# Gated linear recurrence block followed by a top-2 mixture-of-experts layer

A Trainium2 kernel in raw Bass, and a series of changes to it. Each change is traced through the code, then its result is given.

Eight groups of 512 tokens pass through a normalisation, three-term split matmuls on PE, sigmoid gates on ACT, a scan on DVE and a projection; Pool forms the gated residual. Each token is then routed to two of eight experts and its row is scattered to a DRAM area from which SP loads 256 rows for each full or half tile. Expert weights land raw in the two buffers `wraw`, and ACT, DVE and Pool split them into `SH` and `SL` for `layer1` and `layer2`. Eight early tiles of experts 0 and 1 run before the loop over all experts, whose trip counts sit in registers. Named semaphores order everything, and SBUF bytes are reused by closing the stacks `gone` and `mixing` before later buffers are allocated.

## The inputs

The reference program's inputs, by name, type and shape:

~~~text
L0_attn_x: float32 [4, 1024, 256]
L0_attn_rms_scale: float32 [256]
L0_attn_split_scale: float32 [256]
L0_attn_W_K: float32 [256, 512]
L0_attn_W_ugg: float32 [256, 1536]
L0_attn_W_out: float32 [512, 256]
L0_ffn_Wg: float32 [256, 8]
L0_ffn_bg: float32 [8]
L0_ffn_W1: float32 [8, 256, 1024]
L0_ffn_b1: float32 [8, 1024]
L0_ffn_W2: float32 [8, 1024, 256]
L0_ffn_b2: float32 [8, 256]
L0_c: float32 [4, 256]
L0_wmod: float32 [256, 1536]
~~~

## The kernel

This version passes the check below. Parts that the changes do not touch are left out, as marked.

~~~python
from contextlib import ExitStack
import concourse.bass as bass
from concourse import mybir
F32 = mybir.dt.float32
F32R = mybir.dt.float32r
BF16 = mybir.dt.bfloat16
I32 = mybir.dt.int32
ALU = mybir.AluOpType
ACT = mybir.ActivationFunctionType
AX = mybir.AxisListType.X
D = 256
H = 512
E = 8
FF = 1024
NF = FF // 128
T = 512
TE = 256
MW = 8
DW = D + MW
NG = 8
NB = 4
TOK = NG * T
CAP = TOK
MAGIC = 0x5F3759DF
NE0, NE = 5, 8
SPARE = E * CAP + E * 256
SENT = 16 * 8
KINDS = (("k_ready", 0), ("in_gated", 2), ("scanned", 1), ("o_gated", 3))
X_LOADED = ("x_loaded0", "x_loaded1", "x_loaded2")
SEMAPHORES = (
    "x_loaded0", "x_loaded1", "x_loaded2", "wk_loaded", "wugg_loaded", "wout_loaded", "wmod_loaded", "wmod2_loaded",
    "vec_loaded", "gate_loaded", "b2_loaded0", "b2_loaded1", "const_made", "iota_made", "vec_turned", "vec_copied", "c_sigmoid",
    "c_silu", "scale_made", "mod_made", "mod0_copied", "mod_copied", "mod_guarded", "mod_written", "mod_loaded0",
    "mod_loaded1", "mod_loaded2", "zero_made", "pads_zeroed", "w_high", "w_low", "wout_gated",
    "x_stats", "x_scaled", "h_ready", "h_squared", "rms_ready", "xn_ready", "xn_turned", "xn_high", "xn_low",
    "hx_ready", "main_done", "in_gated", "k_ready", "out_gated", "u_gated", "w_ready", "scanned",
    "o_gated", "projected", "x2_ready", "x2_stored0", "x2_stored1",
    "x2_summed", "x2_mean", "x2_squared", "x2_stats", "x2_scaled", "x2_scaled_last", "h2_ready", "h2_ready_last", "h2_turned", "h2t_copied", "logits_done",
    "chosen", "ranked", "ranks_read", "places_ready", "sent0", "sent4", "sent5", "sent6", "counted", "first_bound", "second_bound",
    "total_counted", "counts_ready", "gate_diff", "gate_sigmoid", "weights_ready", "pad_places", "pads_sent0",
    "pads_sent1", "few_ready", "pads_done", "meta_made", "meta_copied", "gb_loaded", "tick_pool", "tick_sp",
    "rows_raw", "raw_loaded0", "raw_loaded1", "split_high1", "split_high2", "split_low1", "split_low2", "rows_loaded",
    "rows_turned", "rows_high", "rows_low", "layer1_done", "gelu_done", "hidden_low", "layer2_done", "y_taken",
    "y_ready", "y_sent0", "y_sent1", "dve_a", "dve_b", "dve_c", "dve_d", "act_own", "pool_own",
)
def build(nc, x, rms, split, W_K, W_ugg, W_out, Wg, bg, W1, b1, W2, b2, c, wmod, out):
    x_rows = x.rearrange("b s d -> (b s) d")
    out_rows = out.rearrange("b s d -> (b s) d")
    Xd = nc.dram_tensor("disp_x", (SPARE + 128, DW), F32, kind="Internal").ap()
    Xm = Xd.rearrange("r (q c) -> (r q) c", c=MW)
    modd = nc.dram_tensor("mod_rows", (NB, 6 * D), F32, kind="Internal").ap()
    def rows(t, g):
        return t[g * T:(g + 1) * T, :].rearrange("(j p) d -> p j d", p=128)
    with ExitStack() as ctx:
        def sb(stack, name, shape, dt=F32):
            return stack.enter_context(nc.sbuf_tensor(name, shape, dt))
# ... lines 57 to 109 left out
        tp = [ctx.enter_context(nc.psum_tensor(f"tp{i}", [128, 512], F32)) for i in range(2)]
        mm = [ctx.enter_context(nc.psum_tensor(f"mm{i}", [128, 512], F32)) for i in range(4)]
        yb = [ctx.enter_context(nc.psum_tensor(f"yb{i}", [128, 512], F32)) for i in range(2)]
# ... lines 113 to 122 left out
        SH, SL = [None, None], [None, None]
        with ExitStack() as gone:
            sqj = sb(gone, "sqj", [128, 4, D])
            wo = sb(gone, "wo", [128, 4, D])
            wog[0] = sb(gone, "wog0", [128, 4, D])
            xb[2] = sb(gone, "xb2", [128, 4, D])
            hb[0] = sb(gone, "hb0", [128, 4, D])
            hb[1] = sb(gone, "hb1", [128, 4, D])
            xb[0] = sb(gone, "xb0", [128, 4, D])
            xnb = sb(gone, "xnb", [128, 4, D])
            xh[0] = sb(gone, "xh0", [128, 2, T], F32R)
            xl[0] = sb(gone, "xl0", [128, 2, T], F32R)
        SH[0] = sb(ctx, "SH0", [128, 4096], F32R)
        SL[0] = sb(ctx, "SL0", [128, 4096], F32R)
        xin = sb(ctx, "xin", [128, 2, DW])
        fh = sb(ctx, "fh", [128, 2, TE], F32R)
        fl = sb(ctx, "fl", [128, 2, TE], F32R)
        gbr = sb(ctx, "gbr", [128, 2, D])
        with ExitStack() as mixing:
            WH = sb(mixing, "WH", [128, 2, 2048], F32R)
            WL = sb(mixing, "WL", [128, 2, 2048], F32R)
            xh[1] = sb(mixing, "xh1", [128, 2, T], F32R)
            xl[1] = sb(mixing, "xl1", [128, 2, T], F32R)
            xb[1] = sb(mixing, "xb1", [128, 4, D])
            hb[2] = sb(mixing, "hb2", [128, 4, D])
            ob = sb(mixing, "ob", [128, T])
            og = sb(mixing, "og", [128, 2, T])
            sqk = sb(mixing, "sqk", [128, 4, D])
            wog[1] = sb(mixing, "wog1", [128, 4, D])
            hb[3] = sb(mixing, "hb3", [128, 4, D])
            kb = sb(mixing, "kb", [128, 4, T + 1])
            sgi = sb(mixing, "sgi", [128, 2, T])
            cy = sb(mixing, "cy", [128, 4])
        SH[1] = sb(ctx, "SH1", [128, 4096], F32R)
        SL[1] = sb(ctx, "SL1", [128, 4096], F32R)
        hl = sb(ctx, "hl", [128, NF, TE], F32R)
        hh = sb(ctx, "hh", [128, NF, TE], F32R)
        ysb = sb(ctx, "ysb", [128, 2, D])
        ytmp = sb(ctx, "ytmp", [128, 2, D])
        fr = sb(ctx, "fr", [128, 2, 128])
        x2f = x2b[:, :, :, :].rearrange("p a j d -> p (a j d)")
        b2b = x2f.rearrange("p (e d) -> p e d", e=E)
        modr = x2f[0:NB, 0:6 * D]
        mtmp = x2f[0:NB, 6 * D:8 * D].rearrange("p (a d) -> p a d", a=2)
        h2f = h2all[:, :, :].rearrange("p a d -> p (a d)")
        wmod_sb = h2f[:, 0:12 * D].rearrange("p (c n) -> p c n", c=2)
        zfill = h2all[:, 31, :]
        wraw = [wraw0[:, :], h2f[:, 0:4096]]
        wat = wraw[0].rearrange("p (c n) -> p c n", c=2)
# ... lines 172 to 180 left out
        S = {name: ctx.enter_context(nc.semaphore("s_" + name)) for name in SEMAPHORES}
        own = {"dve_a": 0, "dve_b": 0, "dve_c": 0, "act_own": 0, "pool_own": 0}
        def past(e, name, n):
            if n > 0:
                e.wait_ge(S[name], n)
        def bc(ap, j):
            return ap.unsqueeze(1).to_broadcast([128, j, ap.shape[-1]])
        def link(e, ins, name):
            own[name] += 1
            ins.then_inc(S[name], 1)
            e.wait_ge(S[name], own[name])
        def lk(e, ins, name):
            own[name] += 1
            n = own[name]
            ins.then_inc(S[name], 1)
            yield
            e.wait_ge(S[name], n)
        def weave(*chains):
            live = list(chains)
            while live:
                for chain in list(live):
                    if next(chain, "done") == "done":
                        live.remove(chain)
        def some(n, *chains):
            for _ in range(n):
                for chain in chains:
                    next(chain, None)
        def mod(b, n):
            return mb[:, b % 3, n * D:(n + 1) * D]
        def kinds_of(part):
            return slice(0, H) if part == 0 else slice(H, 4 * H)
        def routing(g):
            return tp[0 if g < NG - 2 else 1]
        def at_logits(g):
            return routing(g)[:, 0:4 * E]
        def at_places(g):
            return routing(g)[:, 128:128 + 4 * E]
        def at_base(g):
            return routing(g)[:, 160:160 + E]
        def at_totals():
            return tp[1][:, 256:256 + E]
        def early(i):
            return 0 if i < NE0 else 1
        def split_high(e, n, q):
            r = slice(q * 512, (q + 1) * 512)
            if q in (0, 4):
                e.wait_ge(S[f"raw_loaded{n % 2}"], 32 * (n // 2 + 1))
            done = S["split_high1" if q < 4 else "split_high2"]
            if q < 4 and n >= 2:
                e.tensor_copy(SH[n % 2][:, r], wraw[n % 2][:, r]).then_inc(done, 1)
            else:
                e.activation(SH[n % 2][:, r], wraw[n % 2][:, r], ACT.Copy).then_inc(done, 1)
        def split_low(e, n, q):
            r = slice(q * 512, (q + 1) * 512)
            e.wait_ge(S["split_high1" if q < 4 else "split_high2"], 4 * n + q % 4 + 1)
            e.tensor_tensor(SL[n % 2][:, r], wraw[n % 2][:, r], SH[n % 2][:, r].bitcast(F32), ALU.subtract)\
                .then_inc(S["split_low1" if q < 4 else "split_low2"], 1)
        def split_done(e, n):
            e.wait_ge(S["split_low1"], 4 * (n + 1))
            e.wait_ge(S["split_low2"], 4 * (n + 1))
        def counts_of(e):
            rs = [e.alloc_register(f"counts{h}") for h in range(2)]
            for h in range(2):
                e.reg_load(rs[h], kpk[0:1, h:h + 1])
            return rs
        def count_of(e, rs, n):
            k, half = (e.alloc_register(f"{name}{n}") for name in ("tiles", "half"))
            e.reg_alu(half, rs[n // (E // 2)], 5 * (n % (E // 2)), ALU.logical_shift_right)
            e.reg_alu(k, half, 1, ALU.logical_shift_right)
            e.reg_alu(k, k, 15, ALU.bitwise_and)
            e.reg_alu(half, half, 1, ALU.bitwise_and)
            return e.snap(k, min_val=1, max_val=CAP // TE - 1), half
        def more_tiles(e, rs, n, tile):
            k, half = count_of(e, rs, n)
            with e.If_ne(half, 0):
                tile(False, 1)
            with e.Fori(0, k):
                tile(False, 2)
        def tiles(e, rs, n, tile):
            tile(True, 2)
            more_tiles(e, rs, n, tile)
        def counter(e, engine, names):
            now = dict.fromkeys(names, 0)
            rl = {}
            def grow(name, by):
                if rl:
                    e.reg_add(rl[name], rl[name], by)
                else:
                    now[name] += by
            def due(name, by=0):
                if by:
                    grow(name, by)
                if rl:
                    e.wait_ge(S[name], rl[name])
                    if engine in ("pool", "sp"):
                        e.sem_inc(S["tick_" + engine], 1)
                elif now[name]:
                    e.wait_ge(S[name], now[name])
            def to_registers():
                for name in names:
                    r = e.alloc_register(f"{engine}_{name}")
                    e.reg_mov(r, now[name])
                    rl[name] = r
            return due, grow, to_registers
        def pads_put(e, n):
            for j in range(2):
                e.indirect_dma_start(out=Xm, out_offset=bass.IndirectOffsetOnAxis(ap=prei[:, j, n:n + 1], axis=0),
                                     in_=prem[:, j, :], in_offset=None).then_inc(S["pads_sent1" if n else "pads_sent0"], 16)
        def sp_program(e):
            def load_w1(n):
                raw = wraw[n % 2]
                e.dma_start(raw[:, 0:2048].rearrange("p (c n) -> p c n", c=2),
                            W1[n].rearrange("(c p) n -> p c n", p=128)).then_inc(S[f"raw_loaded{n % 2}"], 16)
            def load_w2(n):
                raw = wraw[n % 2]
                e.dma_start(raw[:, 2048:4096].rearrange("p (c n) -> p c n", c=NF),
                            W2[n].rearrange("(c p) n -> p c n", p=128)).then_inc(S[f"raw_loaded{n % 2}"], 16)
# ... lines 298 to 321 left out
            for n in range(E):
                e.dma_start(Xd[n * CAP:n * CAP + 128, :], zfill).then_inc(S["pads_zeroed"], 16)
            e.dma_start(Xd[SPARE:SPARE + 128, 0:D], zfill[:, 0:D]).then_inc(S["pads_zeroed"], 16)
            e.wait_ge(S["meta_made"], 4)
# ... lines 326 to 331 left out
            def store_x2(g):
                e.wait_ge(S["x2_ready"], g + 1)
                e.dma_start(rows(out_rows, g), x2b[:, g % 2, :, :]).then_inc(S[f"x2_stored{g % 2}"], 16)
            for g in range(NG):
# ... lines 336 to 338 left out
                if g + 3 < NG:
                    e.wait_ge(S["hx_ready"], g + 1)
                    e.dma_start(xb[g % 3][:, :, :], rows(x_rows, g + 3)).then_inc(S[X_LOADED[g % 3]], 16)
                if g == NG - 1:
# ... lines 343 to 350 left out
            def rows_at(n):
                e.reg_alu(r_at, r_pos, r_last, ALU.min)
                e.reg_add(r_at, r_at, n * CAP)
                e.reg_add(r_pos, r_pos, 128)
                return Xd[bass.ds(e.snap(r_at, min_val=0, max_val=E * CAP - 128), 128), :]
            def early_rows():
                e.reg_alu(r_at, r_pos, r_last, ALU.min)
                e.reg_alu(r_at, r_at, r_spare, ALU.max)
                e.reg_add(r_pos, r_pos, 128)
                return Xd[bass.ds(e.snap(r_at, min_val=0, max_val=SPARE), 128), :]
            def load(n):
                for j in range(2):
                    e.dma_start(xin[:, j, :], rows_at(n)).then_inc(S["rows_loaded"], 16)
            def early_load():
                for j in range(2):
                    e.dma_start(xin[:, j, :], early_rows()).then_inc(S["rows_loaded"], 16)
            def bound(q):
                e.reg_load(r_end, boundi[0:1, q:q + 1])
                e.reg_add(r_last, r_end, -128)
                e.reg_alu(r_spare, r_last, 31, ALU.arith_shift_right)
                e.reg_alu(r_spare, r_spare, SPARE, ALU.bitwise_and)
# ... lines 372 to 380 left out
            for i in range(1, NE):
# ... lines 382 to 386 left out
                    e.wait_ge(S["sent5"], SENT)
                    bound(1)
                if i == NE0:
                    e.reg_mov(r_late[0], r_pos)
                    bound(2)
                    e.reg_add(r_end, r_end, CAP)
                    e.reg_add(r_last, r_last, CAP)
                    e.reg_mov(r_pos, CAP)
                early_load()
                if i == 3:
                    split_done(e, 0)
                    load_w2(2)
                if i == 4:
                    e.wait_ge(S["x2_scaled"], NG)
                    e.wait_ge(S["x2_stored0"], 16 * (NG // 2))
                    e.wait_ge(S["x2_stored1"], 16 * (NG // 2))
                    e.dma_start(b2b[:, 1:E, :].rearrange("p e d -> p (e d)"),
                                b2[1:E, :].rearrange("e d -> (e d)").partition_broadcast(128)).then_inc(S["b2_loaded1"], 16)
            e.reg_alu(r_pos, r_pos, r_end, ALU.min)
            e.reg_add(r_late[1], r_pos, -CAP)
# ... lines 407 to 413 left out
            for n in range(E):
                if n == 1:
                    e.wait_ge(S["pads_done"], 1)
                if n:
                    e.reg_load(r_last, nmint[0:1, n:n + 1])
                    e.reg_mov(r_pos, r_late[1] if n == 1 else 0)
                def tile(first, parts):
                    due("rows_turned", 1)
                    due("meta_copied", 1)
                    load(n)
                    if parts == 1:
                        e.reg_add(r_pos, r_pos, -128)
                    if first and n + 1 < E:
                        split_done(e, n - 1)
                        load_w1(n + 1)
                if n:
                    tile(True, 2)
                more_tiles(e, ks, n, tile)
                if n and n + 2 < E:
                    split_done(e, n)
                    load_w2(n + 2)
            due("rows_turned", 1)
            due("meta_copied", 1)
            for j in range(2):
                e.dma_start(xin[:, j, :], Xd[0:128, :]).then_inc(S["rows_loaded"], 16)
        def pool_program(e):
            e.memset(ident[:, :], 0.0).then_inc(S["const_made"], 1)
            e.memset(upper[:, :], 1.0).then_inc(S["const_made"], 1)
            e.memset(ones[:, :], 1.0).then_inc(S["const_made"], 1)
# ... lines 443 to 459 left out
            for i in range(E // 2):
                e.memset(p32[:, :, i], float(32 ** i)).then_inc(S["iota_made"], 1)
            e.iota(ioi[:, 178:180], [[128, 2]], base=0, channel_multiplier=0).then_inc(S["iota_made"], 1)
            for i in range(3):
                e.memset(iof[:, 204 + i:205 + i], float((i + 1) * TE)).then_inc(S["iota_made"], 1)
            e.memset(bounds[:, 0:1], 0.0).then_inc(S["iota_made"], 1)
            e.memset(bounds[:, 6:7], float(CAP)).then_inc(S["iota_made"], 1)
            e.memset(prem[:, :, :], 0.0).then_inc(S["meta_made"], 1)
            e.wait_ge(S["meta_made"], 1)
# ... lines 469 to 486 left out
            def beside(g, hc):
                e.wait_ge(S["u_gated"], 4 * g + hc + 1)
# ... lines 489 to 500 left out
            def gate_wout(b):
                e.wait_ge(S["wout_loaded"], 16)
                e.wait_ge(S[f"mod_loaded{b % 3}"], 16 * (b // 3 + 1))
                past(e, "projected", 8 * (b - 1))
                e.tensor_tensor(wog[b % 2][:, :, :], wo[:, :, :], bc(mod(b, 2), 4), ALU.mult)\
                    .then_inc(S["wout_gated"], 1)
            def gate_h(g):
# ... lines 508 to 512 left out
                link(e, e.tensor_tensor(hg, hg, bc(mod(b, 2), 4), ALU.mult), "pool_own")
                e.tensor_tensor(hg, hg, xb[g % 3][:, :, :], ALU.add).then_inc(S["hx_ready"], 1)
            def ln2_modulate(g):
                b = g // 2
# ... lines 517 to 574 left out
            def add(j):
                e.indirect_dma_start(out=out_rows, out_offset=bass.IndirectOffsetOnAxis(ap=tokb[:, j:j + 1], axis=0),
                                     in_=ysb[:, j, :], in_offset=None, compute_op=ALU.add)\
                    .then_inc(S["y_sent1" if j else "y_sent0"], 16)
            def add_first():
                due("y_ready", 1)
                due("y_sent0")
                due("y_sent1")
                add(0)
            def add_second():
                due("y_sent0", 16)
                add(1)
                grow("y_sent1", 16)
# ... lines 588 to 616 left out
            for n in range(E):
                def tile(first, parts):
                    if first and n + 1 < E:
                        e.wait_ge(S["split_low1"], 4 * (n + 2))
                        e.wait_ge(S["split_low2"], 4 * (n + 1) + 1)
                        for q in range(5, 8):
                            split_low(e, n + 1, q)
                    add_first()
                    if parts == 2:
                        due("y_ready", 1)
                    gather()
                    if parts == 2:
                        add_second()
                    else:
                        grow("y_sent0", 16)
                if n:
                    tile(True, 2)
                more_tiles(e, ks, n, tile)
            due("gb_loaded", 32)
            due("y_sent0")
            due("y_sent1")
        def act_program(e):
            due, grow, to_registers = counter(e, "act", ("layer1_done", "layer2_done", "rows_turned", "rows_low"))
            def weights_high(part, k):
                cols = kinds_of(part)
                e.wait_ge(S[("wk_loaded", "wugg_loaded")[part]], 16)
                e.wait_ge(S["scale_made"], 1)
                e.activation(WH[:, k, cols], wat[:, k, cols], ACT.Copy, scale=sv[:, k:k + 1]).then_inc(S["w_high"], 1)
            def mod_rows(n):
                e.wait_ge(S["mod_made"], n + 3)
                e.activation(modr[:, n * 512:(n + 1) * 512], mm[n][0:NB, :], ACT.Copy).then_inc(S["mod_copied"], 1)
            def ln1_scale(g):
                e.wait_ge(S["x_stats"], g + 1)
# ... lines 650 to 661 left out
            def ln1_xn(g):
                e.wait_ge(S["rms_ready"], g + 1)
                past(e, "xn_turned", 2 * g)
                for j in range(4):
                    i = e.activation(xnb[:, j, :], hb[g % 4][:, j, :], ACT.Copy, scale=rin[:, g % 2, j:j + 1])
                i.then_inc(S["xn_ready"], 1)
            def xn_high(g):
                for k in range(2):
                    e.wait_ge(S["xn_turned"], 2 * g + k + 1)
                    past(e, "main_done", 16 * (g - 1))
                    e.activation(xh[g % 2][:, k, :], tp[k][:, :], ACT.Copy).then_inc(S["xn_high"], 1)
            def gates_in(g, hc):
                n = 4 * g + hc
# ... lines 675 to 677 left out
                e.wait_ge(S["main_done"], 4 * n + 1)
                e.activation(kb[:, hc, 1:T + 1], mm[0][:, :], ACT.Sigmoid).then_inc(S["k_ready"], 1)
                e.wait_ge(S["main_done"], 4 * n + 2)
                past(e, "u_gated", n - 1)
                e.activation(sgi[:, n % 2, :], mm[1][:, :], ACT.Sigmoid).then_inc(S["in_gated"], 1)
            def gate_out(g, hc):
                n = 4 * g + hc
                e.wait_ge(S["main_done"], 4 * n + 4)
                e.activation(mm[3][:, :], mm[3][:, :], ACT.Sigmoid).then_inc(S["out_gated"], 1)
            def ln2_square(g):
                e.wait_ge(S["x2_mean"], g + 1)
# ... lines 689 to 710 left out
            def h2t_copy(g):
                past(e, "logits_done", g)
                for k in range(2):
                    e.wait_ge(S["h2_turned"], 2 * g + k + 1)
                    e.activation(h2T[:, k, :], tp[k][:, :], ACT.Copy).then_inc(S["h2t_copied"], 1)
            def h2t_copy_half(g, half):
                past(e, "logits_done", g)
                e.wait_ge(S["h2_turned"], 2 * g + half + 1)
                e.activation(h2T[:, :, half * 256:(half + 1) * 256], tp[1][:, :].rearrange("p (k t) -> p k t", k=2), ACT.Copy)\
                    .then_inc(S["h2t_copied"], 1)
            def gate_sigmoid(g):
                e.wait_ge(S["gate_diff"], g + 1)
                past(e, "weights_ready", g)
                if g < NG - 2:
                    e.activation(sgw[:, :, :], exw[:, :, :], ACT.Sigmoid).then_inc(S["gate_sigmoid"], 1)
                else:
                    e.activation(sgw[:, :, :], exw[:, :, :], ACT.Tanh, scale=0.5).then_inc(S["gate_sigmoid"], 1)
            def high_rows():
                due("rows_turned", 1)
                e.activation(fh[:, :, :], rowsT, ACT.Copy).then_inc(S["rows_high"], 1)
                grow("rows_low", 1)
            e.wait_ge(S["const_made"], 4)
            e.activation(gl[:, :], zcol[:, :], ACT.Sigmoid)
            e.wait_ge(S["vec_turned"], 1)
            e.activation(vT[:, :], tp[0][:, 0:76], ACT.Copy).then_inc(S["vec_copied"], 1)
            e.wait_ge(S["vec_copied"], 1)
            e.activation(sgc[:, :], vT[:, 68:76], ACT.Sigmoid).then_inc(S["c_sigmoid"], 1)
            ln1_scale(0)
            weights_high(0, 0)
            weights_high(0, 1)
# ... lines 741 to 748 left out
            for g in range(NG):
# ... lines 750 to 753 left out
                if g == NG - 1:
                    e.wait_ge(S["projected"], 4 * (NG - 2))
                    e.wait_ge(S["hx_ready"], NG - 1)
                    for q in range(4, 8):
                        split_high(e, 0, q)
# ... lines 759 to 791 left out
                if g == NG - 2:
                    e.wait_ge(S["wout_gated"], NB)
                    for q in range(4):
                        split_high(e, 0, q)
            def gelu(n, f, parts):
                c_ = slice(0, 128 * parts)
                due("layer1_done", 1)
                due("layer2_done", 1)
                bias = vT[:, n * NF + f:n * NF + f + 1]
                e.activation(hh[:, f, c_], mm[f % 4][:, c_], ACT.Gelu_apprx_tanh, bias=bias)
                e.activation(mm[f % 4][:, c_], mm[f % 4][:, c_], ACT.Gelu_apprx_tanh, bias=bias)\
                    .then_inc(S["gelu_done"], 1)
            g = NG - 1
            e.wait_ge(S["x2_ready"], g)
            e.wait_ge(S["hx_ready"], NG)
            e.activation(gl[:, :], zcol[:, :], ACT.Gelu_apprx_tanh)
            h2t_copy_half(g - 1, 0)
# ... lines 809 to 832 left out
                        split_high(e, 1, 0)
                    if i == 3 and f in (2, 4, 6):
                        split_high(e, 1, f // 2)
                high_rows()
            e.wait_ge(S["counts_ready"], 2)
            ks = counts_of(e)
            to_registers()
            for n in range(E):
                def tile(first, parts):
                    if parts == 1:
                        due("rows_low")
                        e.activation(fr[:, :, :], rowsT[:, :, 0:128], ACT.Copy).then_inc(S["rows_raw"], 1)
                    for f in range(NF):
                        gelu(n, f, parts)
                        if first and n + 1 < E and f >= 4:
                            split_high(e, n + 1, f)
                    high_rows()
                if n:
                    tile(True, 2)
                more_tiles(e, ks, n, tile)
        def pe_program(e):
            due, grow, to_registers = counter(e, "pe", ("hidden_low", "y_taken", "rows_loaded", "rows_low", "rows_raw"))
            def main_part(g, hc, part):
                n = 4 * g + hc
                e.wait_ge(S["xn_low"], 2 * g + 2)
                e.wait_ge(S["w_low"], 4)
                if n == 0:
                    e.wait_ge(S["mod_copied"], 3)
                    e.wait_ge(S["mod0_copied"], 2)
                for q in range(2 * part, 2 * part + 2):
                    emptied, kind = KINDS[q]
                    past(e, emptied, n)
                    c0 = kind * H + hc * 128
                    for k in range(2):
                        for t, (a, b) in enumerate(((WH, xh), (WH, xl), (WL, xh))):
                            i = e.matmul(mm[q][:, :], a[:, k, c0:c0 + 128], b[g % 2][:, k, :],
                                         start=(k == 0 and t == 0), stop=(k == 1 and t == 2))
                    i.then_inc(S["main_done"], 1)
            def main(g, hc):
                main_part(g, hc, 0)
                main_part(g, hc, 1)
# ... lines 874 to 941 left out
            def turn():
                due("rows_loaded", 32)
                for k in range(2):
                    for j in range(2):
                        i = e.transpose(rowsT[:, k, j * 128:(j + 1) * 128], xin[:, j, k * 128:(k + 1) * 128], ident[:, :])
                i.then_inc(S["rows_turned"], 1)
            def layer1(n, f):
                w1h, w1l = (t[n % 2][:, 0:2048].rearrange("p (c n) -> p c n", c=2) for t in (SH, SL))
                if f >= 4:
                    due("hidden_low", 1)
                for k in range(2):
                    for t, (a, b) in enumerate(((w1h, fh), (w1h, fl), (w1l, fh))):
                        i = e.matmul(mm[f % 4][:, 0:TE], a[:, k, f * 128:(f + 1) * 128], b[:, k, :],
                                     start=(k == 0 and t == 0), stop=(k == 1 and t == 2))
                i.then_inc(S["layer1_done"], 1)
            def layer1_half(n, f):
                w1 = wraw[n % 2][:, 0:2048].rearrange("p (c n) -> p c n", c=2)
                if f >= 4:
                    due("hidden_low", 1)
                for k in range(2):
                    i = e.matmul(mm[f % 4][:, 0:128], w1[:, k, f * 128:(f + 1) * 128], fr[:, k, :], start=(k == 0), stop=(k == 1))
                i.then_inc(S["layer1_done"], 1)
            def layer2(n, f, parts):
                w2h, w2l = (t[n % 2][:, 2048:4096].rearrange("p (c n) -> p c n", c=NF) for t in (SH, SL))
                if f >= 4:
                    due("hidden_low", 1)
                for j in range(parts):
                    for t, (a, b) in enumerate(((hh, w2h), (hh, w2l), (hl, w2h))):
                        i = e.matmul(yb[0][:, j * D:(j + 1) * D], a[:, f, j * 128:(j + 1) * 128], b[:, f, :],
                                     start=(f == 0 and j == 0 and t == 0), stop=(f == NF - 1 and t == 2),
                                     skip_group_check=True)
                i.then_inc(S["layer2_done"], 1)
            e.wait_ge(S["const_made"], 6)
            e.wait_ge(S["vec_loaded"], 64)
# ... lines 976 to 1018 left out
            e.sem_inc(S["layer2_done"], NF)
            e.wait_ge(S["split_low1"], 4)
            for i in range(NE):
                n = early(i)
# ... lines 1023 to 1025 left out
                for f in range(NF):
# ... lines 1027 to 1035 left out
                    if i == 0 and f == 4:
                        e.wait_ge(S["split_low2"], 4)
                        e.wait_ge(S["x2_ready"], NG)
                    if i == 1 and f == 1:
# ... lines 1040 to 1055 left out
                    layer2(n, f, 2)
            e.wait_ge(S["counts_ready"], 2)
            ks = counts_of(e)
            to_registers()
            for n in range(E):
                if n:
                    split_done(e, n)
                def tile(first, parts):
                    due("rows_low", 1)
                    if parts == 1:
                        due("rows_raw", 1)
                    lag = 4 if parts == 2 else 6
                    for f in range(NF):
                        if parts == 2:
                            layer1(n, f)
                        else:
                            layer1_half(n, f)
                        if f == lag:
                            due("y_taken", 1)
                        if f >= lag:
                            layer2(n, f - lag, parts)
                    layer2(n, NF - lag, parts)
                    turn()
                    for f in range(NF - lag + 1, NF):
                        layer2(n, f, parts)
                if n:
                    tile(True, 2)
                more_tiles(e, ks, n, tile)
        def dve_program(e):
# ... lines 1085 to 1106 left out
            def ln1_stats(g):
                e.wait_ge(S[X_LOADED[g % 3]], 16 * (g // 3 + 1))
                yield from moments(xb[g % 3][:, :, :], 0, rsn[:, g % 2, :, :], "x_scaled", g - 1, "x_stats")
            def ln1_norm(g):
                e.wait_ge(S["h_squared"], g + 1)
                v, y, a, d = (nt[:, q, :] for q in range(4, 8))
                yield from lk(e, e.tensor_scalar(v, ss[:, g % 2, :], 1.0 / D, 1e-34, ALU.mult, ALU.max), "dve_a")
                yield from rsqrt(v, y, a)
                yield from lk(e, e.tensor_tensor(d, v, y, ALU.mult), "dve_a")
                yield from lk(e, e.tensor_scalar(d, d, 1e-8, None, ALU.add), "dve_a")
                past(e, "xn_ready", g - 1)
                e.reciprocal(rin[:, g % 2, :], d).then_inc(S["rms_ready"], 1)
            def weights_low(part, k):
                cols = kinds_of(part)
                e.wait_ge(S["w_high"], 2 * part + k + 1)
                e.scalar_tensor_tensor(WL[:, k, cols], wat[:, k, cols], sv[:, k:k + 1], WH[:, k, cols].bitcast(F32),
                                       ALU.mult, ALU.subtract).then_inc(S["w_low"], 1)
            def mod_guards():
                def guard(n, t, name):
# ... lines 1126 to 1136 left out
            def xn_low(g):
                for k in range(2):
                    e.wait_ge(S["xn_high"], 2 * g + k + 1)
                    e.tensor_tensor(xl[g % 2][:, k, :], tp[k][:, :], xh[g % 2][:, k, :].bitcast(F32), ALU.subtract)\
                        .then_inc(S["xn_low"], 1)
            def low_rows():
                due("rows_high", 1)
                e.tensor_tensor(fl[:, :, :], rowsT, fh[:, :, :].bitcast(F32), ALU.subtract).then_inc(S["rows_low"], 1)
            def columns():
                due("rows_loaded", 32)
                e.tensor_reduce(xm[:, :, :], xin[:, :, D:DW].unsqueeze(3), AX, ALU.max).then_inc(S["meta_copied"], 1)
            def recur(g, hc):
                n = 4 * g + hc
                e.wait_ge(S["in_gated"], n + 1)
                e.wait_ge(S["main_done"], 4 * n + 3)
                e.tensor_tensor(mm[2][:, :], mm[2][:, :], sgi[:, n % 2, :], ALU.mult).then_inc(S["u_gated"], 1)
                e.wait_ge(S["k_ready"], n + 1)
                e.wait_ge(S["u_gated"], n + 1)
                e.scalar_tensor_tensor(mm[2][:, :], kb[:, hc, 1:T + 1], 1.0, mm[2][:, :], ALU.subtract, ALU.mult)\
                    .then_inc(S["w_ready"], 1)
                e.wait_ge(S["w_ready"], n + 1)
                e.tensor_tensor_scan(ob[:, :], kb[:, hc, 0:T], mm[2][:, :], cy[:, hc:hc + 1] if g % 2 else 0.0,
                                     ALU.mult, ALU.add).then_inc(S["scanned"], 1)
                e.wait_ge(S["scanned"], n + 1)
                e.wait_ge(S["out_gated"], n + 1)
                past(e, "projected", n - 1)
                e.tensor_tensor(og[:, n % 2, :], ob[:, :], mm[3][:, :], ALU.mult).then_inc(S["o_gated"], 1)
                if g % 2 == 0:
                    link(e, e.tensor_copy(cy[:, hc:hc + 1], ob[:, T - 1:T]), "dve_a")
# ... lines 1166 to 1191 left out
                def wide(v):
                    return v.unsqueeze(2).to_broadcast([128, 4, E])
                def first(src, mx, to):
                    yield from lk(e, e.tensor_tensor(rt[:, 0, :, :], src, wide(mx), ALU.is_equal), "dve_b")
                    yield from lk(e, e.tensor_tensor(rt[:, 0, :, :], rt[:, 0, :, :], em8, ALU.mult), "dve_b")
                    yield from lk(e, e.tensor_reduce(rmin[:, :], rt[:, 0, :, :], AX, ALU.min), "dve_b")
                    yield from lk(e, e.tensor_tensor(to, em8, wide(rmin[:, :]), ALU.is_equal), "dve_b")
# ... lines 1199 to 1287 left out
            def counts():
                yield from lk(e, e.tensor_scalar(nf[:, 1, :], nf[:, 0, :], -128.0, None, ALU.add), "dve_a")
                e.tensor_scalar(nmint[:, :], nf[:, 1, :], 0.0, None, ALU.max).then_inc(S["counts_ready"], 1)
                yield
                yield from lk(e, e.tensor_reduce(kf3[:, 2:3], nf[:, 1, :], AX, ALU.min), "dve_a")
                e.tensor_scalar(few[:, :], kf3[:, 2:3], 0.0, None, ALU.is_lt).then_inc(S["few_ready"], 1)
                yield
            def tile_counts():
# ... lines 1296 to 1308 left out
            e.wait_ge(S["mod_made"], 1)
            e.tensor_scalar(mb[:, 0, D:2 * D], mm[3][:, 0:D], 1.0, None, ALU.add).then_inc(S["mod0_copied"], 1)
            e.wait_ge(S["mod_made"], 2)
            e.tensor_copy(mb[:, 0, 0:D], yb[0][:, 0:D]).then_inc(S["mod0_copied"], 1)
# ... lines 1313 to 1322 left out
            for g in range(NG):
                if g == 0:
                    mod_guards()
                    weave(ln1_stats(1))
                elif g + 2 < NG:
                    weave(ln1_stats(g + 2), ln1_norm(g + 1))
                elif g + 1 < NG:
                    weave(ln1_norm(g + 1))
                else:
                    e.wait_ge(S["x2_ready"], NG - 2)
                    for q in range(4):
                        split_low(e, 0, q)
                recur(g, 0)
                if g >= 1:
                    add_y(g - 1)
                if g >= 2:
                    weave(top2(g - 2))
                recur(g, 1)
                if g == 0:
                    weave(ln1_norm(1), ln1_stats(2))
# ... lines 1343 to 1357 left out
            def mark(ins):
                ins.then_inc(S["dve_d"], 1)
            def hidden(f, parts):
                w_ = slice(0, 128 * parts)
                due("gelu_done", 1)
                e.tensor_tensor(hl[:, f, w_], mm[f % 4][:, w_], hh[:, f, w_].bitcast(F32), ALU.subtract)\
                    .then_inc(S["hidden_low"], 1)
            def row_weights(f, end, following):
                if f in range(1, 6):
                    due("dve_d", 1)
                if f == 0:
                    mark(e.tensor_tensor(a, at, nom[:, :].unsqueeze(2).to_broadcast([128, 2, 2]), ALU.is_ge))
                if f == 1:
                    mark(e.scalar_tensor_tensor(b, at, end, a, ALU.is_lt, ALU.mult))
                if f == 2:
                    mark(e.tensor_tensor(c_, b, xm[:, :, 0:2], ALU.mult))
                if f == 3:
                    mark(e.tensor_reduce(wB[:, :], c_, AX, ALU.add))
                if f == 4:
                    mark(following())
                if f == 5:
                    mark(e.tensor_reduce(tokn[:, :], xm[:, :, 4].bitcast(I32).unsqueeze(2), AX, ALU.max))
            def result(b2row, parts, fresh):
                due("layer2_done", NF)
                e.tensor_tensor(ytmp[:, 0:parts, :], yb[0][:, 0:parts * D].rearrange("p (j d) -> p j d", j=parts),
                                bc(b2row, parts), ALU.add).then_inc(S["y_taken"], 1)
                due("y_taken", 1)
                for j in range(parts):
# ... lines 1386 to 1451 left out
            for n in range(E):
                if n == 1:
                    mark(e.tensor_tensor(nom[:, :], nom0, bounds[:, 9:10].to_broadcast([128, 2]), ALU.add))
                    due("dve_d", 1)
                elif n:
                    mark(e.tensor_scalar(nom[:, :], nom0, float(n * CAP), None, ALU.add))
                    due("dve_d", 1)
                def tile(first, parts):
                    for f in range(NF):
                        hidden(f, parts)
                        row_weights(f, float((n + 1) * CAP), lambda: e.tensor_scalar(nom[:, :], nom[:, :], float(128 * parts), None, ALU.add))
                        if first and n + 1 < E:
                            if f < 4:
                                split_high(e, n + 1, f)
                            if f in range(1, 6):
                                split_low(e, n + 1, f - 1)
                    due("dve_d", 1)
                    low_rows()
                    due("gb_loaded", 32)
                    columns()
                    result(b2b[:, n, :] if n else b2e[:, :], parts, False)
# ... lines 1473 to 1477 left out
        def _(e):
            sp_program(e)
        @block.gpsimd
        def _(e):
            pool_program(e)
        @block.scalar
        def _(e):
            act_program(e)
        @block.tensor
        def _(e):
            pe_program(e)
        @block.vector
        def _(e):
            dve_program(e)
INPUTS = ("L0_attn_x", "L0_attn_rms_scale", "L0_attn_split_scale", "L0_attn_W_K", "L0_attn_W_ugg", "L0_attn_W_out",
          "L0_ffn_Wg", "L0_ffn_bg", "L0_ffn_W1", "L0_ffn_b1", "L0_ffn_W2", "L0_ffn_b2", "L0_c", "L0_wmod")
def kernel(**inputs):
# ... lines 1495 to 1499 left out
    for name in INPUTS:
        a = np.ascontiguousarray(inputs[name])
        arrays["in_" + name] = a
        args.append(nc.dram_tensor("in_" + name, a.shape, mybir.dt.from_np(a.dtype), kind="ExternalInput").ap())
    out = nc.dram_tensor("out_x", (NB, TOK // NB, D), F32, kind="ExternalOutput").ap()
# ... lines 1505 to 1508 left out
~~~

## The check

Each version is built for the chip and then run in the instruction-level simulator with its race detector on. The run must end, and the outputs must be finite and agree with the reference within bounds. A version can fail by a data race (a PSUM bank conflict among them), a semaphore race, a deadlock, NaN or inf, wrong values, a read of memory that it has not written, or a refusal by the build. The simulator fills memory that was never written with NaN and refuses most reads of bytes that still belong to an earlier tile.

## Change 1, to the kernel above

~~~diff
--- before.py
+++ after.py
@@ -39,7 +39,7 @@
     "chosen", "ranked", "ranks_read", "places_ready", "sent0", "sent4", "sent5", "sent6", "counted", "first_bound", "second_bound",
     "total_counted", "counts_ready", "gate_diff", "gate_sigmoid", "weights_ready", "pad_places", "pads_sent0",
     "pads_sent1", "few_ready", "pads_done", "meta_made", "meta_copied", "gb_loaded", "tick_pool", "tick_sp",
-    "rows_raw", "raw_loaded0", "raw_loaded1", "split_high1", "split_high2", "split_low1", "split_low2", "rows_loaded",
+    "raw_loaded0", "raw_loaded1", "split_high1", "split_high2", "split_low1", "split_low2", "rows_loaded",
     "rows_turned", "rows_high", "rows_low", "layer1_done", "gelu_done", "hidden_low", "layer2_done", "y_taken",
     "y_ready", "y_sent0", "y_sent1", "dve_a", "dve_b", "dve_c", "dve_d", "act_own", "pool_own",
 )
@@ -159,7 +159,6 @@
         hh = sb(ctx, "hh", [128, NF, TE], F32R)
         ysb = sb(ctx, "ysb", [128, 2, D])
         ytmp = sb(ctx, "ytmp", [128, 2, D])
-        fr = sb(ctx, "fr", [128, 2, 128])
         x2f = x2b[:, :, :, :].rearrange("p a j d -> p (a j d)")
         b2b = x2f.rearrange("p (e d) -> p e d", e=E)
         modr = x2f[0:NB, 0:6 * D]
@@ -252,10 +251,10 @@
             return e.snap(k, min_val=1, max_val=CAP // TE - 1), half
         def more_tiles(e, rs, n, tile):
             k, half = count_of(e, rs, n)
+            with e.Fori(0, k):
+                tile(False, 2)
             with e.If_ne(half, 0):
                 tile(False, 1)
-            with e.Fori(0, k):
-                tile(False, 2)
         def tiles(e, rs, n, tile):
             tile(True, 2)
             more_tiles(e, rs, n, tile)
@@ -393,8 +392,10 @@
                     e.reg_add(r_last, r_last, CAP)
                     e.reg_mov(r_pos, CAP)
                 early_load()
+                if i == 2:
+                    split_done(e, 0)
+                    load_w1(2)
                 if i == 3:
-                    split_done(e, 0)
                     load_w2(2)
                 if i == 4:
                     e.wait_ge(S["x2_scaled"], NG)
@@ -421,11 +422,9 @@
                     due("rows_turned", 1)
                     due("meta_copied", 1)
                     load(n)
-                    if parts == 1:
-                        e.reg_add(r_pos, r_pos, -128)
-                    if first and n + 1 < E:
-                        split_done(e, n - 1)
-                        load_w1(n + 1)
+                    if first and n + 2 < E:
+                        split_done(e, n)
+                        load_w1(n + 2)
                 if n:
                     tile(True, 2)
                 more_tiles(e, ks, n, tile)
@@ -728,7 +727,6 @@
             def high_rows():
                 due("rows_turned", 1)
                 e.activation(fh[:, :, :], rowsT, ACT.Copy).then_inc(S["rows_high"], 1)
-                grow("rows_low", 1)
             e.wait_ge(S["const_made"], 4)
             e.activation(gl[:, :], zcol[:, :], ACT.Sigmoid)
             e.wait_ge(S["vec_turned"], 1)
@@ -839,9 +837,6 @@
             to_registers()
             for n in range(E):
                 def tile(first, parts):
-                    if parts == 1:
-                        due("rows_low")
-                        e.activation(fr[:, :, :], rowsT[:, :, 0:128], ACT.Copy).then_inc(S["rows_raw"], 1)
                     for f in range(NF):
                         gelu(n, f, parts)
                         if first and n + 1 < E and f >= 4:
@@ -851,7 +846,7 @@
                     tile(True, 2)
                 more_tiles(e, ks, n, tile)
         def pe_program(e):
-            due, grow, to_registers = counter(e, "pe", ("hidden_low", "y_taken", "rows_loaded", "rows_low", "rows_raw"))
+            due, grow, to_registers = counter(e, "pe", ("hidden_low", "y_taken", "rows_loaded", "rows_low"))
             def main_part(g, hc, part):
                 n = 4 * g + hc
                 e.wait_ge(S["xn_low"], 2 * g + 2)
@@ -954,13 +949,6 @@
                         i = e.matmul(mm[f % 4][:, 0:TE], a[:, k, f * 128:(f + 1) * 128], b[:, k, :],
                                      start=(k == 0 and t == 0), stop=(k == 1 and t == 2))
                 i.then_inc(S["layer1_done"], 1)
-            def layer1_half(n, f):
-                w1 = wraw[n % 2][:, 0:2048].rearrange("p (c n) -> p c n", c=2)
-                if f >= 4:
-                    due("hidden_low", 1)
-                for k in range(2):
-                    i = e.matmul(mm[f % 4][:, 0:128], w1[:, k, f * 128:(f + 1) * 128], fr[:, k, :], start=(k == 0), stop=(k == 1))
-                i.then_inc(S["layer1_done"], 1)
             def layer2(n, f, parts):
                 w2h, w2l = (t[n % 2][:, 2048:4096].rearrange("p (c n) -> p c n", c=NF) for t in (SH, SL))
                 if f >= 4:
@@ -1062,14 +1050,9 @@
                     split_done(e, n)
                 def tile(first, parts):
                     due("rows_low", 1)
-                    if parts == 1:
-                        due("rows_raw", 1)
                     lag = 4 if parts == 2 else 6
                     for f in range(NF):
-                        if parts == 2:
-                            layer1(n, f)
-                        else:
-                            layer1_half(n, f)
+                        layer1(n, f)
                         if f == lag:
                             due("y_taken", 1)
                         if f >= lag:
@@ -1459,7 +1442,7 @@
                 def tile(first, parts):
                     for f in range(NF):
                         hidden(f, parts)
-                        row_weights(f, float((n + 1) * CAP), lambda: e.tensor_scalar(nom[:, :], nom[:, :], float(128 * parts), None, ALU.add))
+                        row_weights(f, float((n + 1) * CAP), lambda: e.tensor_scalar(nom[:, :], nom[:, :], float(TE), None, ALU.add))
                         if first and n + 1 < E:
                             if f < 4:
                                 split_high(e, n + 1, f)
~~~

The change drops `fr`, `rows_raw` and `layer1_half`, runs half tiles through `layer1` after the `Fori` loop, and issues `load_w1` one expert earlier. Two things are to be checked: whether every read of the W1 half of `wraw[n % 2]` is finished before `load_w1(n + 2)` overwrites it, and whether `r_pos` and `nom` name the same rows for a half tile that now comes last.

With `layer1_half` gone, W1 in `wraw[n % 2]` is read by `split_high` and `split_low` for q = 0 to 3. Each `split_low` waits for `split_high1` at 4n + q + 1 and adds 1 to `split_low1`, so `split_done(e, n)`, at 4(n + 1), stands behind all eight reads. Expert n + 1 cannot supply those counts: DVE splits it after `hidden` of expert n, which needs `layer1`, which PE starts after its own `split_done(e, n)`. For expert 0, PE waits for `split_low1` at 4 before any early tile. `load_w1(2)` at `i == 2`, with `load_w2(2)`, brings `raw_loaded0` to the 64 that `split_high(e, 2, 0)` awaits.

`rows_at` adds 128 to `r_pos` and `load` calls it twice: 256 per tile. `nom` gains `float(TE)`, 256, per tile. After k trips both name the row behind the last full tile, where the half tile starts. The next expert resets both. `layer1` fills 256 columns, but `gelu`, `hidden` and `layer2` use `128 * parts` of them.

Verdict: it passes the check.

Result: the version passed the check.

## Change 2, on top of change 1

This one passes the check and is taken as given; a later change starts from it.

~~~diff
--- before.py
+++ after.py
@@ -429,7 +429,6 @@
                     tile(True, 2)
                 more_tiles(e, ks, n, tile)
                 if n and n + 2 < E:
-                    split_done(e, n)
                     load_w2(n + 2)
             due("rows_turned", 1)
             due("meta_copied", 1)
@@ -635,7 +634,7 @@
             due("y_sent0")
             due("y_sent1")
         def act_program(e):
-            due, grow, to_registers = counter(e, "act", ("layer1_done", "layer2_done", "rows_turned", "rows_low"))
+            due, grow, to_registers = counter(e, "act", ("layer1_done", "layer2_done", "rows_turned"))
             def weights_high(part, k):
                 cols = kinds_of(part)
                 e.wait_ge(S[("wk_loaded", "wugg_loaded")[part]], 16)
@@ -1313,6 +1312,7 @@
                     weave(ln1_norm(g + 1))
                 else:
                     e.wait_ge(S["x2_ready"], NG - 2)
+                    e.wait_ge(S["hx_ready"], NG - 1)
                     for q in range(4):
                         split_low(e, 0, q)
                 recur(g, 0)
~~~

## Change 3, to the kernel above

~~~diff
--- before.py
+++ after.py
@@ -252,10 +252,10 @@
             return e.snap(k, min_val=1, max_val=CAP // TE - 1), half
         def more_tiles(e, rs, n, tile):
             k, half = count_of(e, rs, n)
+            with e.Fori(0, k):
+                tile(False, 2)
             with e.If_ne(half, 0):
                 tile(False, 1)
-            with e.Fori(0, k):
-                tile(False, 2)
         def tiles(e, rs, n, tile):
             tile(True, 2)
             more_tiles(e, rs, n, tile)
@@ -393,8 +393,10 @@
                     e.reg_add(r_last, r_last, CAP)
                     e.reg_mov(r_pos, CAP)
                 early_load()
+                if i == 2:
+                    split_done(e, 0)
+                    load_w1(2)
                 if i == 3:
-                    split_done(e, 0)
                     load_w2(2)
                 if i == 4:
                     e.wait_ge(S["x2_scaled"], NG)
~~~

The change runs the `Fori` loop before the half tile in `more_tiles`, and adds `split_done(e, 0)` and `load_w1(2)` at early tile 2. Two things are to be checked: whether `wraw[n % 2]` holds expert n's W1 whenever `layer1_half` reads it, and whether the loads counted on `raw_loaded0` match the thresholds in `split_high`, with no load writing while a split reads.

`layer1_half(n, f)` reads `wraw[n % 2][:, 0:2048]` on PE, while `split_done` counts only splits. At `i == 2` `load_w1(2)` replaces expert 0's W1, so expert 0's half tile multiplies by expert 2's weights. That shows only when outputs are compared; order breaks during the run.

SP's late loop still has `split_done(e, n - 1)` and `load_w1(n + 1)`, so expert 1's first tile loads expert 2's W1 again. Expert 0's half tile, when `half` is nonzero, now comes just before. Ahead of that load SP waits for the half tile's rows to be turned, and PE turns them inside the preceding full tile, ahead of `layer2` for f = 5 to 7 and then `layer1_half`. `meta_copied` also comes from the preceding tile. SP therefore writes `wraw[0]` unordered against PE's reads: a data race.

The counts fail too: five loads by then make `raw_loaded0` 80, so expert 4's threshold of 96 needs only one of its halves. That wait belongs to expert 3's first tile, after the race.

Verdict: it fails with a data race.

Result: the version failed with a data race.

~~~text
RaceCondition: Single-core race (core 0)
WRITE(wraw) without proper synchronization with prior op READ(wraw) which is PE instruction #2151, but this WRITE is only synchronized with PE instructions through #2132. The current op is SDMA packets on HWDGE queue of SP (qSPDynamicHW) engines 0,1,2,3,4,5,6,7,8,9,10,11,12,13,14,15 (#74 on engine 0).
Prior Instruction I-7645 :  PE Matmult wait:S[s_rows_raw]>=R[PE_pe_rows_raw] out=[dt.float32@mm0_set:[[512, 128], [1, 128]]] in=[dt.float32@fr_set:[[256, 128], [1, 128]], dt.float32@wraw_set:[[4096, 128], [1, 128]]] start_tensor_calc=True stop_tensor_calc=False tile_size=(128, 128) tile_position=(0, 0) 
[cut]
~~~

## Change 4, on top of change 2

~~~diff
--- before.py
+++ after.py
@@ -1312,7 +1312,6 @@
                     weave(ln1_norm(g + 1))
                 else:
                     e.wait_ge(S["x2_ready"], NG - 2)
-                    e.wait_ge(S["hx_ready"], NG - 1)
                     for q in range(4):
                         split_low(e, 0, q)
                 recur(g, 0)
~~~

The change removes the DVE wait on `hx_ready` that stood before the four `split_low` calls of expert 0 in the last group. Two things are to be checked: whether the wait on `x2_ready` orders every earlier access to the buffers under `SL[0][:, 0:2048]` before those writes, and whether the reads of `wraw[0]` and `SH[0]` in `split_low` are ordered after the writes that fill them.

`gone` allocates `sqj`, `wo`, `wog0`, `xb2`, `hb0`, `hb1`, `xb0` in that order, 4096 bytes per partition each. `SH[0]` has 16384 bytes and takes the first four; `SL[0][:, 0:2048]` takes the next 8192, `hb0` and `hb1`. `ln1_xn` indexes `hb[g % 4]`, so their last groups are 4 and 5. DVE still waits for `x2_ready` at NG - 2 = 6, which counts the finished results of groups 0 to 5. `gate_h(6)`, whose increment the removed wait awaited, reads `xb[0]`, and `xb0` starts on the byte after the last one of `hb1`. No access to the written bytes is left open.

`split_high(e, 0, 0)` on ACT waits for `raw_loaded0` at 32, which is 16 from `load_w1(0)` plus 16 from `load_w2(0)`, so all of `wraw[0]` has landed. ACT then fills `SH[0]` for q = 0 to 3 in its iteration NG - 2, adding 1 to `split_high1` each time, and the Trainium skill (PSUM) calls its queue strict FIFO. `split_low(e, 0, q)` waits for q + 1, so its own block of `SH[0]` is written.

Verdict: it passes the check.

Result: the version passed the check.
